# Rebalancing of input loads, the query hi/lo split and the FFN bias evacuation across engines

A Trainium2 kernel in raw Bass, reviewed for correctness before it was run.

## The reference

~~~python
import numpy as np
import jax
import jax.numpy as jnp
def _softmax(x, axis=-1):
    return jax.nn.softmax(x, axis=axis)
def _gelu(x):
    return jax.nn.gelu(x, approximate=True)
def _silu(x):
    return jax.nn.silu(x)
def _sigmoid(x):
    return jax.nn.sigmoid(x)
def _layernorm(x, axis=-1, eps=1e-05):
    m = jnp.mean(x, axis=axis, keepdims=True)
    v = jnp.var(x, axis=axis, keepdims=True)
    return (x - m) / jnp.sqrt(v + eps)
def _scatter_add(tgt, idx, src, axis=0):
    return tgt.at[idx].add(src)
def _segment_sum(src, seg, n):
    return jax.ops.segment_sum(src, seg, n)
kernel_name = 'mk_xattn_ffn_d1_seqx_r8_14cac1'
def setup_inputs(seed: int=0):
    np.random.seed(seed)
    _w = jnp.asarray
    def _rec_inputs():
        import jax
        import jax.numpy as jnp
        _rk = jax.random.key(seed)
        x = -0.0002928 + 1 * jax.random.normal(jax.random.fold_in(_rk, 1), (2, 256, 256), jnp.float32)
        _lenS = 256 - jax.random.randint(jax.random.fold_in(_rk, 7), (2,), 0, max(1, 256 // 4) + 1, jnp.int32)
        _lenS2 = 512 - jax.random.randint(jax.random.fold_in(_rk, 8), (2,), 0, max(1, 512 // 4) + 1, jnp.int32)
        _ctx_512P = jax.random.normal(jax.random.fold_in(_rk, 11), (2, 16, 64), jnp.float32)
        _ctx_512c = jax.random.dirichlet(jax.random.fold_in(_rk, 511), 0.3 * jnp.ones((16,), jnp.float32), (2, 512))
        _ctx_512t = jnp.einsum('bsk,bkd->bsd', _ctx_512c, _ctx_512P)
        _ctx_512t = _ctx_512t * jax.lax.rsqrt(jnp.mean(jnp.square(_ctx_512t)) + 1e-12) * 0.953939
        ctx_512 = 0.000227908 + 0.99994 * (_ctx_512t + 0.3 * jax.random.normal(jax.random.fold_in(_rk, 611), (2, 512, 64), jnp.float32))
        return (x, ctx_512)
    x, ctx_512 = _rec_inputs()
    def _L0_xattn_setup():
        import jax, jax.numpy as jnp
        import numpy as np
        B, S, L = (2, 128, 128)
        DIM_Q, H, K, D_C, D_CQ, R = (256, 16, 128, 64, 192, 64)
        def _rope_tables(seq_len, dim, dtype):
            inv_freq = 1.0 / 10000.0 ** (jnp.arange(0, dim, 2, dtype=dtype) / dim)
            t = jnp.arange(seq_len, dtype=dtype)
            freqs = t[:, None] * inv_freq[None, :]
            sin = jnp.repeat(jnp.sin(freqs), 2, axis=-1)
            cos = jnp.repeat(jnp.cos(freqs), 2, axis=-1)
            return (sin, cos)
        def _rotate_half(x):
            h = x.shape[-1] // 2
            return jnp.concatenate([-x[..., h:], x[..., :h]], axis=-1)
        key = jax.random.key(seed)
        ks = jax.random.split(key, 8)
        s_in = 1.0 / np.sqrt(DIM_Q)
        s_k = 1.0 / np.sqrt(K)
        s_cq = 1.0 / np.sqrt(D_CQ)
        s_c = 1.0 / np.sqrt(D_C)
        return {'hidden_q': jax.random.normal(ks[0], (B, S, DIM_Q), jnp.float32), 'kv_c': jax.random.normal(ks[1], (B, L, D_C), jnp.float32), 'Wq': jax.random.normal(ks[2], (H * K, DIM_Q), jnp.float32) * s_in, 'w_kc_q': jax.random.normal(ks[3], (H, K, D_CQ), jnp.float32) * s_k, 'w_kc_kv': jax.random.normal(ks[4], (H, K, D_C), jnp.float32) * s_k, 'W_qr': jax.random.normal(ks[5], (H, D_CQ, R), jnp.float32) * s_cq / np.sqrt(R), 'W_kr': jax.random.normal(ks[6], (H, D_C, R), jnp.float32) * s_c, 'Wo': jax.random.normal(ks[7], (DIM_Q, H * K), jnp.float32) * s_k}
    _L0_xattn_all = _L0_xattn_setup()
    _L0_xattn_in = {k: v for k, v in _L0_xattn_all.items() if k in ('Wq', 'w_kc_q', 'w_kc_kv', 'W_qr', 'W_kr', 'Wo')}
    del _L0_xattn_all
    def _L0_ffn_setup():
        import jax, jax.numpy as jnp
        import numpy as np
        NBITS = 4
        OUT_F = 256
        IN_F = 256
        def _bit_ste(w, nbits):
            step = float(2 ** nbits - 1)
            w = jnp.clip(w, -1.0, 1.0)
            return jnp.round(jnp.abs(w) * step) / step * jnp.sign(w)
        key = jax.random.key(seed)
        ks = jax.random.split(key, 6)
        ex = np.arange(NBITS - 1, -1, -1)
        exps = jnp.asarray(2.0 ** ex / (2.0 ** NBITS - 1), dtype=jnp.float32)
        inp = {'input': jax.random.normal(ks[0], (8, 256, IN_F), dtype=jnp.float32), 'pweight': jax.random.normal(ks[1], (OUT_F, IN_F, NBITS), dtype=jnp.float32), 'nweight': jax.random.normal(ks[2], (OUT_F, IN_F, NBITS), dtype=jnp.float32), 'exps': exps, 'bexps': exps, 'mask_weight': jnp.ones((NBITS,), dtype=jnp.float32), 'scale': jnp.array([0.05], dtype=jnp.float32), 'pbias': jax.random.uniform(ks[3], (OUT_F, NBITS), dtype=jnp.float32, minval=0.0, maxval=float(2 ** NBITS - 1)) // 1.0 % 2.0, 'nbias': jax.random.uniform(ks[4], (OUT_F, NBITS), dtype=jnp.float32, minval=0.0, maxval=float(2 ** NBITS - 1)) // 1.0 % 2.0, 'biasscale': jnp.array([0.05], dtype=jnp.float32)}
        return inp
    _L0_ffn_all = _L0_ffn_setup()
    _L0_ffn_in = {k: v for k, v in _L0_ffn_all.items() if k in ('pweight', 'nweight', 'exps', 'bexps', 'mask_weight', 'scale', 'pbias', 'nbias', 'biasscale')}
    del _L0_ffn_all
    return {'x': x, 'ctx_512': ctx_512, 'L0_xattn_Wq': _L0_xattn_in['Wq'], 'L0_xattn_w_kc_q': _L0_xattn_in['w_kc_q'], 'L0_xattn_w_kc_kv': _L0_xattn_in['w_kc_kv'], 'L0_xattn_W_qr': _L0_xattn_in['W_qr'], 'L0_xattn_W_kr': _L0_xattn_in['W_kr'], 'L0_xattn_Wo': _L0_xattn_in['Wo'], 'L0_ffn_pweight': _L0_ffn_in['pweight'], 'L0_ffn_nweight': _L0_ffn_in['nweight'], 'L0_ffn_exps': _L0_ffn_in['exps'], 'L0_ffn_bexps': _L0_ffn_in['bexps'], 'L0_ffn_mask_weight': _L0_ffn_in['mask_weight'], 'L0_ffn_scale': _L0_ffn_in['scale'], 'L0_ffn_pbias': _L0_ffn_in['pbias'], 'L0_ffn_nbias': _L0_ffn_in['nbias'], 'L0_ffn_biasscale': _L0_ffn_in['biasscale']}
def reference(x, ctx_512, L0_xattn_Wq, L0_xattn_w_kc_q, L0_xattn_w_kc_kv, L0_xattn_W_qr, L0_xattn_W_kr, L0_xattn_Wo, L0_ffn_pweight, L0_ffn_nweight, L0_ffn_exps, L0_ffn_bexps, L0_ffn_mask_weight, L0_ffn_scale, L0_ffn_pbias, L0_ffn_nbias, L0_ffn_biasscale):
    import jax
    import jax.numpy as jnp
    def _L0_xattn_ref(hidden_q, kv_c, Wq, w_kc_q, w_kc_kv, W_qr, W_kr, Wo):
        import jax, jax.numpy as jnp
        import numpy as np
        B, S, L = (2, 128, 128)
        DIM_Q, H, K, D_C, D_CQ, R = (256, 16, 128, 64, 192, 64)
        def _rope_tables(seq_len, dim, dtype):
            inv_freq = 1.0 / 10000.0 ** (jnp.arange(0, dim, 2, dtype=dtype) / dim)
            t = jnp.arange(seq_len, dtype=dtype)
            freqs = t[:, None] * inv_freq[None, :]
            sin = jnp.repeat(jnp.sin(freqs), 2, axis=-1)
            cos = jnp.repeat(jnp.cos(freqs), 2, axis=-1)
            return (sin, cos)
        def _rotate_half(x):
            h = x.shape[-1] // 2
            return jnp.concatenate([-x[..., h:], x[..., :h]], axis=-1)
        b, s, _ = hidden_q.shape
        l = kv_c.shape[1]
        q_hk = (hidden_q @ Wq.T).reshape(b, s, H, K)
        q_big = jnp.einsum('bshk,hkq->bshq', q_hk, w_kc_q)
        sin, cos = _rope_tables(l, D_C, kv_c.dtype)
        kv_rope = kv_c * cos[None] + _rotate_half(kv_c) * sin[None]
        q_r = jnp.einsum('bshq,hqr->bhsr', q_big, W_qr)
        k_r = jnp.einsum('bld,hdr->bhlr', kv_rope, W_kr)
        scores = jnp.einsum('bhsr,bhlr->bhsl', q_r, k_r)
        attn = jax.nn.softmax(scores, axis=-1)
        ctx_c = jnp.einsum('bhsl,bld->bhsd', attn, kv_rope)
        ctx_lat = jnp.einsum('bhsd,hkd->bshk', ctx_c, w_kc_kv)
        out = ctx_lat.reshape(b, s, H * K) @ Wo.T
        return out
    def _L0_ffn_ref(input, pweight, nweight, exps, bexps, mask_weight, scale, pbias, nbias, biasscale):
        import jax, jax.numpy as jnp
        import numpy as np
        NBITS = 4
        OUT_F = 256
        IN_F = 256
        def _bit_ste(w, nbits):
            step = float(2 ** nbits - 1)
            w = jnp.clip(w, -1.0, 1.0)
            return jnp.round(jnp.abs(w) * step) / step * jnp.sign(w)
        temp = 1.0
        mask = jax.nn.sigmoid(mask_weight)
        soft = jax.nn.sigmoid(temp * pweight) - jax.nn.sigmoid(temp * nweight)
        weight = jnp.einsum('oin,n->oi', soft, exps * mask) * scale[0]
        bias_raw = jnp.einsum('on,n->o', pbias - nbias, bexps)
        bias = _bit_ste(bias_raw, NBITS) * biasscale[0]
        return jnp.einsum('bsi,oi->bso', input, weight) + bias
    x = x + _L0_xattn_ref(_layernorm(x, axis=-1), ctx_512, L0_xattn_Wq, L0_xattn_w_kc_q, L0_xattn_w_kc_kv, L0_xattn_W_qr, L0_xattn_W_kr, L0_xattn_Wo)
    x = x + _L0_ffn_ref(_layernorm(x, axis=-1), L0_ffn_pweight, L0_ffn_nweight, L0_ffn_exps, L0_ffn_bexps, L0_ffn_mask_weight, L0_ffn_scale, L0_ffn_pbias, L0_ffn_nbias, L0_ffn_biasscale)
    return x
_drawn_inputs = setup_inputs
def setup_inputs(seed=0):
    import zlib
    import numpy as np
    out = dict(_drawn_inputs(seed))
    spreads = {'L0_ffn_mask_weight': (1.0, 0.6)}
    factors = {'L0_ffn_bexps': 5.742, 'L0_ffn_pbias': 5.432, 'L0_ffn_nbias': 5.738}
    for name, (base, spread) in spreads.items():
        noise = np.random.default_rng([zlib.crc32(name.encode()), seed]).standard_normal(out[name].shape)
        drawn = base * np.exp(spread * noise) if base else spread * noise
        out[name] = jnp.asarray(drawn.astype(out[name].dtype))
    for name, factor in factors.items():
        out[name] = (out[name] * factor).astype(out[name].dtype)
    return out
~~~

## The kernel before

This version passed the check below.

~~~python
from contextlib import ExitStack
import concourse.bass as bass
from concourse import mybir
from concourse.alu_op_type import AluOpType as ALU
import numpy as np
B, S, D = 2, 256, 256
L, DC = 512, 64
H, K, CQ, R = 16, 128, 192, 64
NB = 4
P = 128
TT = S // P
T = B * TT
LT = L // P
DT = D // P
NP = H // 2
QH = CQ // 2
BK = 32
TILES = B * 2 * TT
LAG = 3
EPS = 1e-5
LEVELS = float(2 ** NB - 1)
ROUND = 1.5 * 2.0 ** 23
N_, Q1, CT_, E_, MT_, M_, Q0 = range(7)
STEPS = 7
SLOT_OF = {N_: 0, Q1: 1, CT_: 2, E_: 3, MT_: 4, M_: 5, Q0: 6}
BANK_OF = {N_: 0, Q1: 1, CT_: 0, E_: 1, MT_: 0, M_: 1, Q0: 2}
def step_count(i, n):
    return STEPS * (i + 1) + n + 1 - CT_
def q_count(p, b):
    return step_count(p, Q1) if b else step_count(p - 1, Q0)
def tile_of(j):
    return j // (2 * TT), j % 2, j // 2 % TT
def xattn_ffn_kernel(nc, x, ctx_512, Wq, w_kc_q, w_kc_kv, W_qr, W_kr, Wo, pweight, nweight, exps, bexps,
                     mask_weight, scale, pbias, nbias, biasscale, rope_table, out):
    f32 = mybir.dt.float32
    f32r = mybir.dt.float32r
    ACT = mybir.ActivationFunctionType
    AX = mybir.AxisListType.X
    x_dram = x.rearrange("b (t p) d -> p (b t) d", p=P)
    out_dram = out.rearrange("b (t p) d -> p (b t) d", p=P)
    ctx_dram = ctx_512.rearrange("b (t p) d -> p (b t) d", p=P)
    rope_dram = rope_table.rearrange("(t p) d -> p t d", p=P)
    wq_dram = Wq.rearrange("(h k) d -> k h d", k=K)
    wk_dram = w_kc_q.rearrange("h (i r) (s j c) -> j r s (h i) c", r=BK, s=2, c=BK)
    wkv_dram = w_kc_kv.rearrange("h k d -> k h d")
    wqr_dram = W_qr.rearrange("h (s q) r -> q (h s) r", s=2)
    wo_dram = Wo.rearrange("(i r) (h j c) -> j r h i c", r=BK, j=K // BK, c=BK)
    pw_dram = pweight.rearrange("(t o) i n -> o t (i n)", o=P)
    nw_dram = nweight.rearrange("(t o) i n -> o t (i n)", o=P)
    pb_dram = pbias.rearrange("(t o) n -> o t n", o=P)
    nb_dram = nbias.rearrange("(t o) n -> o t n", o=P)
    with ExitStack() as stack:
        def sb(name, shape, dt=f32):
            return stack.enter_context(nc.sbuf_tensor(name, shape, dt))
        def bank(name):
            return stack.enter_context(nc.psum_tensor(name, [P, 512], f32))
        def sem(name):
            return stack.enter_context(nc.semaphore(name))
        x_rows = sb("x_rows", [P, T, D])
        ctx_rows = sb("ctx_rows", [P, B * LT, DC])
        cos_sin = sb("cos_sin", [P, LT, 2 * DC])
        wq = sb("wq", [P, 2, D])
        wk = sb("wk", [QH, 2, 2 * K])
        wkv = sb("wkv", [P, 2, DC])
        wqr = sb("wqr", [QH, 4, R])
        wkr = sb("wkr", [P, P])
        wo = sb("wo", [P, 2, D])
        pw = sb("pw", [P, DT, D * NB])
        nw = sb("nw", [P, DT, D * NB])
        pb = sb("pb", [P, DT, NB])
        nb = sb("nb", [P, DT, NB])
        bits = sb("bits", [P, 4, NB])
        mask_t = sb("mask_t", [P, NB])
        scales = sb("scales", [P, 2])
        ident = sb("ident", [P, P])
        warm = sb("warm", [P, 1])
        neg_half = sb("neg_half", [P, T])
        stats = sb("stats", [P, T, 6])
        moments = sb("moments", [P, T, 2])
        var_eps = sb("var_eps", [P, T])
        rstd = sb("rstd", [P, T])
        xn = sb("xn", [P, T, D])
        hq_t = sb("hq_t", [P, B, DT, S])
        rot = sb("rot", [P, B * LT, DC])
        kv = sb("kv", [P, B * LT, 2 * DC])
        k_hi = sb("k_hi", [P, B, L], f32r)
        k_lo = sb("k_lo", [P, B, L], f32r)
        wk_t = sb("wk_t", [QH, 2, 2 * K])
        wo_t = sb("wo_t", [P, 2, D])
        wkr_c = sb("wkr_c", [P, 2 * P])
        e = sb("e", [P, 2 * DC])
        m_t = sb("m_t", [P, D])
        m = sb("m", [P, DT, 2 * DC])
        q_hl = sb("q_hl", [P, 2 * B, S], f32r)
        n_all = sb("n_all", [P, NP, D])
        neg_max = sb("neg_max", [P, TILES])
        row_sum = sb("row_sum", [P, TILES])
        row_inv = sb("row_inv", [P, TILES])
        probs = sb("probs", [P, TILES, L])
        probs_t = sb("probs_t", [P, B, LT, 2, S])
        ctx_t = sb("ctx_t", [P, NP, T * P])
        w_ffn = sb("w_ffn", [P, DT, D])
        w_ffn_t = sb("w_ffn_t", [P, DT, D])
        b_raw = sb("b_raw", [P, DT])
        b_col = sb("b_col", [P, DT])
        b_rows = sb("b_rows", [P, D])
        x2 = sb("x2", [P, T, D])
        x2b = sb("x2b", [P, T, D])
        h_t = sb("h_t", [P, 2, D])
        y = sb("y", [P, T, D])
        score_bank = [bank("score0"), bank("score1")]
        trans_bank = [bank("trans0"), bank("trans1")]
        ctx_bank = bank("ctxb")
        work = [bank("work0"), bank("work1"), bank("work2")]
        ld_rope, ld_small, ld_ffn = (sem("ld_" + s) for s in ("rope", "small", "ffn"))
        ld_x, ld_ctx = ([sem(f"ld_{s}{b}") for b in range(B)] for s in ("x", "ctx"))
        ld_wq, ld_wk, ld_wkv, ld_wqr, ld_wkr, ld_wo = (
            sem("ld_" + s) for s in ("wq", "wk", "wkv", "wqr", "wkr", "wo"))
        ident_made = sem("ident_made")
        zeros_made = sem("zeros_made")
        neg_half_made = sem("neg_half_made")
        rstd_made = sem("rstd_made")
        dve_chain = sem("dve_chain")
        pool_chain = sem("pool_chain")
        act_chain = sem("act_chain")
        mask_made = sem("mask_made")
        var_made = sem("var_made")
        xn_made = sem("xn_made")
        wk_turned = sem("wk_turned")
        wo_turned = sem("wo_turned")
        hq_transposed = sem("hq_transposed")
        hq_taken = sem("hq_taken")
        kv_made = [sem(f"kv_made{b}") for b in range(B)]
        k_transposed = sem("k_transposed")
        k_hi_made = sem("k_hi_made")
        k_taken = sem("k_taken")
        work_made = sem("work_made")
        work_taken = sem("work_taken")
        q_hi_made = sem("q_hi_made")
        scored = sem("scored")
        max_made = sem("max_made")
        exp_made = sem("exp_made")
        inv_made = sem("inv_made")
        inv_seen = sem("inv_seen")
        norm_made = sem("norm_made")
        transposed = sem("transposed")
        probs_taken = sem("probs_taken")
        ctx_made = sem("ctx_made")
        ctx_taken = sem("ctx_taken")
        tanh_made = sem("tanh_made")
        ffn_w_made = sem("ffn_w_made")
        bias_made = sem("bias_made")
        ffn_w_transposed = sem("ffn_w_transposed")
        ffn_w_taken = sem("ffn_w_taken")
        bias_spread = sem("bias_spread")
        bias_taken = sem("bias_taken")
        attn_out = sem("attn_out")
        x2_made = sem("x2_made")
        h_transposed = sem("h_transposed")
        h_taken = sem("h_taken")
        ffn_out = sem("ffn_out")
        x2b_made = sem("x2b_made")
        y_made = sem("y_made")
        stored = sem("stored")
        block = stack.enter_context(nc.Block())
        @block.sync
        def _(sp):
            def pair_of(dram, p):
                return dram[:, bass.ds(2 * p, 2), :]
            def load_queries_side(p, first=False):
                if not first:
                    sp.wait_ge(wk_turned, p)
                for j in range(QH // BK):
                    sp.dma_start(wk[j * BK:j * BK + BK, :, :].rearrange("r s (i c) -> r s i c", c=BK),
                                 wk_dram[j, :, :, bass.ds(8 * p, 8), :]).then_inc(ld_wk, 16)
                if not first:
                    sp.wait_ge(work_made, step_count(p - 2, CT_))
                sp.dma_start(wqr[:], wqr_dram[:, bass.ds(4 * p, 4), :]).then_inc(ld_wqr, 16)
                if first:
                    sp.wait_ge(zeros_made, 1)
                for h in range(2):
                    sp.dma_start(wkr[64 * h:64 * h + 64, 64 * h:64 * h + 64],
                                 W_kr[bass.ds(2 * p + h, 1), :, :].rearrange("h d r -> (h d) r"))\
                      .then_inc(ld_wkr, 16)
                if not first:
                    sp.wait_ge(work_made, step_count(p - 2, MT_))
                sp.dma_start(wq[:], pair_of(wq_dram, p)).then_inc(ld_wq, 16)
            def load_values_side(p, first=False):
                if not first:
                    sp.wait_ge(wo_turned, p)
                for j in range(K // BK):
                    for h in range(2):
                        sp.dma_start(wo[j * BK:j * BK + BK, h, :].rearrange("r (i c) -> r i c", c=BK),
                                     wo_dram[j, :, bass.ds(2 * p + h, 1), :, :].rearrange("r h i c -> r (h i) c"))\
                          .then_inc(ld_wo, 16)
                if not first:
                    sp.wait_ge(work_made, step_count(p - 1, N_))
                sp.dma_start(wkv[:], pair_of(wkv_dram, p)).then_inc(ld_wkv, 16)
            load_queries_side(0, first=True)
            load_values_side(0, first=True)
            with sp.Fori(1, NP) as p:
                load_queries_side(p)
                load_values_side(p)
            for n, vec in enumerate((exps, bexps, mask_weight)):
                sp.dma_start(bits[:, n, :], vec.rearrange("(a n) -> a n", a=1).broadcast_to([P, NB]))\
                  .then_inc(ld_small, 16)
            for n, vec in enumerate((scale, biasscale)):
                sp.dma_start(scales[:, n:n + 1], vec.rearrange("(a n) -> a n", a=1).broadcast_to([P, 1]))\
                  .then_inc(ld_small, 16)
            sp.dma_start(pb[:], pb_dram).then_inc(ld_small, 16)
            sp.dma_start(nb[:], nb_dram).then_inc(ld_small, 16)
            sp.dma_start(pw[:], pw_dram).then_inc(ld_ffn, 16)
            sp.dma_start(nw[:], nw_dram).then_inc(ld_ffn, 16)
            for t in range(T):
                sp.wait_ge(y_made, t + 1)
                sp.dma_start(out_dram[:, t, :], y[:, t, :]).then_inc(stored, 16)
            sp.wait_ge(stored, 16 * T)
        def projected(t):
            return work[max(t - 1, 0)][:, (t == 1) * D:(t == 1) * D + D]
        def step_target(i, n):
            g = work[BANK_OF[n]]
            if n == N_:
                return n_all[:, bass.ds(i, 1), :].rearrange("q a d -> q (a d)"), g[:, 0:D]
            return {
                CT_: (wkr_c[:], g[:, 0:2 * P]),
                E_: (e[:], g[:, 0:2 * DC]),
                MT_: (m_t[:], g[:, 0:D]),
                M_: (m[:].rearrange("q t d -> q (t d)"), g[:, 0:D]),
            }[n]
        def rope(eng, b, sem_of, count):
            half = DC // 2
            rows = slice(b * LT, b * LT + LT)
            def chained(instruction):
                count[0] += 1
                instruction.then_inc(sem_of, 1)
                eng.wait_ge(sem_of, count[0])
            eng.wait_ge(ld_ctx[b], 16)
            eng.tensor_tensor(rot[:, rows, 0:half], ctx_rows[:, rows, half:DC], cos_sin[:, :, DC:DC + half], ALU.mult)
            chained(eng.tensor_tensor(rot[:, rows, half:DC], ctx_rows[:, rows, 0:half], cos_sin[:, :, DC + half:2 * DC], ALU.mult))
            chained(eng.tensor_tensor(ctx_rows[:, rows, :], ctx_rows[:, rows, :], cos_sin[:, :, 0:DC], ALU.mult))
            for side in range(2):
                last = eng.tensor_tensor(kv[:, rows, side * DC:side * DC + DC], ctx_rows[:, rows, :],
                                         rot[:, rows, :], ALU.add)
            last.then_inc(kv_made[b], 1)
        @block.gpsimd
        def _(pool):
            chain = [0]
            def link(instruction):
                chain[0] += 1
                instruction.then_inc(pool_chain, 1)
                pool.wait_ge(pool_chain, chain[0])
            pool.memset(wkr[:], 0.0).then_inc(zeros_made, 1)
            pool.dma_start(cos_sin[:], rope_dram).then_inc(ld_rope, 16)
            pool.dma_start(ctx_rows[:, 0:LT, :], ctx_dram[:, 0:LT, :]).then_inc(ld_ctx[0], 16)
            pool.memset(neg_half[:], -0.5).then_inc(neg_half_made, 1)
            link(pool.memset(ident[:], 0.0))
            pool.affine_select(out=ident[:], in_=ident[:], compare_op=ALU.not_equal, fill=1.0, base=0,
                               pattern=[[-1, P]], channel_multiplier=1).then_inc(ident_made, 1)
            pool.wait_ge(neg_half_made, 1)
            for b in range(B):
                pool.wait_ge(var_made, b + 1)
                pool.tensor_tensor(rstd[:, b * TT:b * TT + TT], var_eps[:, b * TT:b * TT + TT],
                                   neg_half[:, 0:TT], ALU.pow).then_inc(rstd_made, 1)
            pool.wait_ge(ld_rope, 16)
            rope(pool, 1, pool_chain, chain)
            def normalise(t, j):
                pool.wait_ge(inv_made, t + 1)
                pool.sem_inc(inv_seen, 1)
                e = probs[:, j, :]
                pool.tensor_scalar(e, e, row_inv[:, j:j + 1], 1.0, ALU.mult, ALU.mult).then_inc(norm_made, 1)
            with pool.Fori(0, NP) as i:
                for j in range(TILES):
                    normalise(TILES * i + j, j)
            def inverse_deviations(tiles, count):
                pool.wait_ge(var_made, B + count)
                pool.tensor_tensor(rstd[:, tiles], var_eps[:, tiles], neg_half[:, tiles], ALU.pow)\
                    .then_inc(rstd_made, 1)
            def residual_bias(t):
                pool.wait_ge(x2_made, t + 1)
                pool.tensor_tensor(x2b[:, t, :], x2[:, t, :], b_rows[:], ALU.add).then_inc(x2b_made, 1)
            inverse_deviations(slice(0, TT), 1)
            pool.wait_ge(bias_taken, 1)
            for t in range(TT):
                residual_bias(t)
            for t in range(TT, T):
                inverse_deviations(slice(t, t + 1), t)
            for t in range(TT, T):
                residual_bias(t)
        @block.scalar
        def _(act):
            act.dma_start(x_rows[:, 0:TT, :], x_dram[:, 0:TT, :]).then_inc(ld_x[0], 16)
            act.wait_ge(neg_half_made, 1)
            act.activation(warm[:], neg_half[:, 0:1], ACT.Exp)
            act.dma_start(x_rows[:, TT:T, :], x_dram[:, TT:T, :]).then_inc(ld_x[1], 16)
            act.dma_start(ctx_rows[:, LT:2 * LT, :], ctx_dram[:, LT:2 * LT, :]).then_inc(ld_ctx[1], 16)
            def take_step(n):
                act.wait_ge(work_made, step_count(-1, n))
                to, what = step_target(-1, n)
                act.activation(to, what, ACT.Copy).then_inc(work_taken, 1)
            def take_hq(b):
                act.wait_ge(hq_transposed, b + 1)
                act.activation(hq_t[:, b, :, :].rearrange("p t s -> p (t s)"), score_bank[b][:], ACT.Copy)\
                   .then_inc(hq_taken, 1)
            def k_high(b):
                act.wait_ge(k_transposed, b + 1)
                act.activation(k_hi[:, b, :], trans_bank[b][:], ACT.Copy).then_inc(k_hi_made, 1)
            def q_high(count, b, g):
                act.wait_ge(work_made, count)
                for h in range(2):
                    last = act.activation(q_hl[0:64, 2 * b + h, :], g[64 * h:64 * h + 64, 0:S], ACT.Copy)
                last.then_inc(q_hi_made, 1)
            def exponentials(t, j):
                act.wait_ge(max_made, t + 1)
                act.activation(probs[:, j, :], score_bank[j % 2][:], ACT.Exp, bias=neg_max[:, j:j + 1],
                               accum_out=row_sum[:, j:j + 1]).then_inc(exp_made, 1)
            def take_transposed(t, j):
                act.wait_ge(transposed, t + 1)
                b, h, tt = tile_of(j)
                act.activation(probs_t[:, b, :, h, tt * P:tt * P + P],
                               trans_bank[j % 2][:].rearrange("p (l t) -> p l t", l=LT),
                               ACT.Copy).then_inc(probs_taken, 1)
            def one_pair(i, first=False, last=False):
                for j in range(TILES):
                    if j == SLOT_OF[Q1]:
                        q_high(q_count(i, 1), 1, work[BANK_OF[Q1]])
                    exponentials(TILES * i + j, j)
                    if j >= LAG or not first:
                        take_transposed(TILES * i + j - LAG, (j - LAG) % TILES)
                    if j == SLOT_OF[Q0] and not last:
                        q_high(q_count(i + 1, 0), 0, work[BANK_OF[Q0]])
                    if first and j == 2:
                        k_high(1)
                    if last and j == 0:
                        act.wait_ge(ld_small, 16 * 7)
                        act.activation(mask_t[:], bits[:, 2, :], ACT.Tanh, scale=0.5).then_inc(mask_made, 1)
                    if last and 1 <= j <= 4:
                        if j == 1:
                            act.wait_ge(ld_ffn, 32)
                        w, ot = (pw, nw)[(j - 1) % 2], (j - 1) // 2
                        act.activation(w[:, ot, :], w[:, ot, :], ACT.Tanh, scale=0.5).then_inc(tanh_made, 1)
            take_step(CT_)
            take_step(E_)
            take_hq(0)
            take_step(MT_)
            k_high(0)
            take_step(M_)
            q_high(q_count(0, 0), 0, work[BANK_OF[Q0]])
            take_hq(1)
            one_pair(0, first=True)
            with act.Fori(1, NP - 1) as i:
                one_pair(i)
            one_pair(NP - 1, last=True)
            for j in (TILES - 3, TILES - 2):
                take_transposed(TILES * (NP - 1) + j, j)
            act.wait_ge(ffn_w_transposed, 1)
            act.activation(w_ffn_t[:].rearrange("p t d -> p (t d)"), score_bank[0][:], ACT.Copy)\
               .then_inc(ffn_w_taken, 1)
            take_transposed(TILES * NP - 1, TILES - 1)
            for t in range(T):
                act.wait_ge(h_transposed, t + 1)
                act.activation(h_t[:, t % 2, :], trans_bank[t % 2][:, 0:D], ACT.Copy).then_inc(h_taken, 1)
        @block.vector
        def _(dve):
            chain = [0]
            def link(instruction):
                chain[0] += 1
                instruction.then_inc(dve_chain, 1)
                dve.wait_ge(dve_chain, chain[0])
            def norm_stats(rows, t):
                link(dve.bn_stats(stats[:, t, :], rows[:, t, :]))
                link(dve.bn_aggr(moments[:, t, :], stats[:, t, :]))
            def norm_apply(rows, t, count):
                dve.wait_ge(rstd_made, count)
                dve.tensor_scalar(xn[:, t, :], rows[:, t, :], moments[:, t, 0:1], rstd[:, t:t + 1],
                                  ALU.subtract, ALU.mult).then_inc(xn_made, 1)
            def turn_wk(p):
                dve.wait_ge(ld_wk, 16 * (QH // BK) * (p + 1))
                dve.transpose(wk_t[:], wk[:]).then_inc(wk_turned, 1)
            def turn_wo(p):
                dve.wait_ge(ld_wo, 16 * 2 * (K // BK) * (p + 1))
                dve.transpose(wo_t[:], wo[:]).then_inc(wo_turned, 1)
            def first_stats(b):
                dve.wait_ge(ld_x[b], 16)
                for t in range(b * TT, b * TT + TT):
                    norm_stats(x_rows, t)
                dve.tensor_scalar(var_eps[:, b * TT:b * TT + TT], moments[:, b * TT:b * TT + TT, 1], EPS, None,
                                  ALU.add).then_inc(var_made, 1)
            def k_low(b):
                dve.wait_ge(k_hi_made, b + 1)
                dve.tensor_tensor(k_lo[:, b, :], trans_bank[b][:], k_hi[:, b, :].bitcast(f32),
                                  ALU.subtract).then_inc(k_taken, 1)
            first_stats(0)
            turn_wk(0)
            for t in range(TT):
                norm_apply(x_rows, t, 1)
            dve.wait_ge(ld_rope, 16)
            rope(dve, 0, dve_chain, chain)
            first_stats(1)
            for t in range(TT, T):
                norm_apply(x_rows, t, 2)
            k_low(0)
            turn_wo(0)
            def take_step(i, n):
                dve.wait_ge(work_made, step_count(i, n))
                to, what = step_target(i, n)
                dve.tensor_copy(to, what).then_inc(work_taken, 1)
            def q_low(p, b, g):
                dve.wait_ge(q_hi_made, 2 * p + b + 1)
                for h in range(2):
                    last = dve.tensor_tensor(q_hl[64:128, 2 * b + h, :], g[64 * h:64 * h + 64, 0:S],
                                             q_hl[0:64, 2 * b + h, :].bitcast(f32), ALU.subtract)
                last.then_inc(work_taken, 1)
            def maxima(t, j):
                dve.wait_ge(scored, t + 1)
                dve.tensor_reduce(neg_max[:, j:j + 1], score_bank[j % 2][:], axis=AX, op=ALU.max,
                                  negate=True).then_inc(max_made, 1)
            def inverses(t, j):
                dve.wait_ge(exp_made, t + 1)
                dve.reciprocal(row_inv[:, j:j + 1], row_sum[:, j:j + 1]).then_inc(inv_made, 1)
            def take_ctx(i, b):
                dve.wait_ge(ctx_made, B * i + b + 1)
                dve.tensor_copy(ctx_t[:, bass.ds(i, 1), b * S:b * S + S].rearrange("q a s -> q (a s)"),
                                ctx_bank[:, 0:S]).then_inc(ctx_taken, 1)
            def ffn_weights(j):
                if j == 0:
                    dve.wait_ge(mask_made, 1)
                    link(dve.tensor_scalar(bits[:, 3, :], mask_t[:], 0.5, 0.5, ALU.mult, ALU.add))
                    link(dve.tensor_tensor(bits[:, 3, :], bits[:, 3, :], bits[:, 0, :], ALU.mult))
                    link(dve.tensor_scalar(bits[:, 3, :], bits[:, 3, :], scales[:, 0:1], 0.5, ALU.mult, ALU.mult))
                if j == 1:
                    link(dve.tensor_tensor(pb[:], pb[:], nb[:], ALU.subtract))
                    for t in range(DT):
                        last = dve.tensor_tensor(pb[:, t, :], pb[:, t, :], bits[:, 1, :], ALU.mult)
                    link(last)
                    link(dve.tensor_reduce(b_raw[:], pb[:], axis=AX, op=ALU.add))
                    link(dve.tensor_scalar(b_raw[:], b_raw[:], -1.0, 1.0, ALU.max, ALU.min))
                    link(dve.tensor_scalar(b_raw[:], b_raw[:], LEVELS, ROUND, ALU.mult, ALU.add))
                    link(dve.tensor_scalar(b_raw[:], b_raw[:], -ROUND, 1.0 / LEVELS, ALU.add, ALU.mult))
                    dve.tensor_scalar(b_col[:], b_raw[:], scales[:, 1:2], None, ALU.mult).then_inc(bias_made, 1)
                if j in (3, 5):
                    ot = (j - 3) // 2
                    dve.wait_ge(tanh_made, 2 * ot + 2)
                    link(dve.tensor_tensor(pw[:, ot, :], pw[:, ot, :], nw[:, ot, :], ALU.subtract))
                if j in (4, 6):
                    ot = (j - 4) // 2
                    w_bits = pw[:, ot, :].rearrange("o (i n) -> o i n", n=NB)
                    link(dve.tensor_scalar(w_ffn[:, ot, :], w_bits[:, :, 0], bits[:, 3, 0:1], None, ALU.mult))
                    for n in range(1, NB):
                        last = dve.scalar_tensor_tensor(w_ffn[:, ot, :], w_bits[:, :, n], bits[:, 3, n:n + 1],
                                                        w_ffn[:, ot, :], ALU.mult, ALU.add)
                        if n < NB - 1:
                            link(last)
                    last.then_inc(ffn_w_made, 1)
            def one_pair(i, first=False, last=False):
                for j in range(TILES):
                    if j == 0 and not last:
                        turn_wk(i + 1)
                    maxima(TILES * i + j, j)
                    if j >= 1 or not first:
                        inverses(TILES * i + j - 1, (j - 1) % TILES)
                    if first and j == 3:
                        k_low(1)
                    if last and j == TILES - 1:
                        inverses(TILES * i + j, j)
                    if j == SLOT_OF[N_]:
                        take_step(i, N_)
                    if j == SLOT_OF[Q1]:
                        q_low(i, 1, work[BANK_OF[Q1]])
                    if not last:
                        if j == 7:
                            turn_wo(i + 1)
                        for n in range(CT_, Q0):
                            if SLOT_OF[n] == j:
                                take_step(i, n)
                        if j == SLOT_OF[Q0]:
                            q_low(i + 1, 0, work[BANK_OF[Q0]])
                    if j == LAG and not first:
                        take_ctx(i - 1, 1)
                    if j == 4 + LAG:
                        take_ctx(i, 0)
                    if last:
                        ffn_weights(j)
            q_low(0, 0, work[BANK_OF[Q0]])
            one_pair(0, first=True)
            with dve.Fori(1, NP - 1) as i:
                one_pair(i)
            one_pair(NP - 1, last=True)
            def residual(tiles):
                dve.wait_ge(attn_out, max(tiles[-1] + 1, TT))
                for t in tiles:
                    dve.tensor_tensor(x2[:, t, :], projected(t), x_rows[:, t, :], ALU.add).then_inc(x2_made, 1)
                for t in tiles:
                    dve.wait_ge(x2_made, t + 1)
                    norm_stats(x2, t)
                those = slice(tiles[0], tiles[-1] + 1)
                dve.tensor_scalar(var_eps[:, those], moments[:, those, 1], EPS, None, ALU.add).then_inc(var_made, 1)
            def take_ctx_tile(tt):
                dve.wait_ge(ctx_made, B * NP + tt)
                dve.tensor_copy(ctx_t[:, NP - 1, S + tt * P:S + tt * P + P], ctx_bank[:, tt * P:tt * P + P])\
                   .then_inc(ctx_taken, 1)
            def finish(t):
                dve.wait_ge(ffn_out, t + 1)
                dve.wait_ge(x2b_made, t + 1)
                dve.tensor_tensor(y[:, t, :], score_bank[t % 2][:, 0:D], x2b[:, t, :], ALU.add).then_inc(y_made, 1)
            residual((0, 1))
            take_ctx_tile(0)
            dve.wait_ge(bias_spread, 1)
            dve.tensor_copy(b_rows[:], score_bank[1][:, 0:D]).then_inc(bias_taken, 1)
            for t in range(TT):
                norm_apply(x2, t, B + 1)
            residual((2,))
            take_ctx_tile(1)
            norm_apply(x2, 2, B + 2)
            residual((3,))
            finish(0)
            norm_apply(x2, 3, B + 3)
            for t in range(1, T):
                finish(t)
        @block.tensor
        def _(pe):
            pe.wait_ge(ident_made, 1)
            def transpose_keys(b):
                pe.wait_ge(kv_made[b], 1)
                for lt in range(LT):
                    last = pe.transpose(trans_bank[b][:, lt * P:lt * P + P], kv[:, b * LT + lt, :], ident[:])
                last.then_inc(k_transposed, 1)
            def transpose_input(b):
                pe.wait_ge(xn_made, TT * (b + 1))
                for n in range(DT):
                    for t in range(TT):
                        last = pe.transpose(score_bank[b][:, n * S + t * P:n * S + t * P + P],
                                            xn[:, b * TT + t, n * P:n * P + P], ident[:])
                last.then_inc(hq_transposed, 1)
            def prepare(i, n, free=False):
                g = work[BANK_OF[n]]
                p = i if n == N_ else i + 1
                if n in (E_, MT_, M_):
                    pe.wait_ge(work_taken, step_count(i, n) - 1)
                elif not free:
                    pe.wait_ge(work_taken, step_count(i, n) - 2)
                if n == CT_:
                    pe.wait_ge(ld_wkr, 32 * (p + 1))
                    pe.transpose(g[:, 0:P], wkr[:], ident[:])
                    pe.wait_ge(ld_wqr, 16 * (p + 1))
                    pe.wait_ge(wk_turned, p + 1)
                    for s in range(2):
                        for h in range(2):
                            last = pe.matmul(g[64 * h:64 * h + 64, P:P + K], wqr[:, 2 * h + s, :],
                                             wk_t[:, s, h * K:h * K + K], start=(s == 0), stop=(s == 1))
                elif n == N_:
                    pe.wait_ge(ld_wkv, 16 * (p + 1))
                    pe.wait_ge(wo_turned, p + 1)
                    for h in range(2):
                        last = pe.matmul(g[64 * h:64 * h + 64, 0:D], wkv[:, h, :], wo_t[:, h, :],
                                         start=True, stop=True)
                elif n == E_:
                    last = pe.matmul(g[:, 0:2 * DC], wkr_c[:, P:2 * P], wkr_c[:, 0:P], start=True, stop=True)
                elif n == MT_:
                    pe.wait_ge(ld_wq, 16 * (p + 1))
                    for h in range(2):
                        last = pe.matmul(g[64 * h:64 * h + 64, 0:D], e[:, h * DC:h * DC + DC], wq[:, h, :],
                                         start=True, stop=True)
                elif n == M_:
                    for t in range(DT):
                        last = pe.transpose(g[:, t * P:t * P + P], m_t[:, t * P:t * P + P], ident[:])
                last.then_inc(work_made, 1)
            def queries(p, b, n):
                pe.wait_ge(work_taken, step_count(p - 1, M_))
                for t in range(DT):
                    last = pe.matmul(work[BANK_OF[n]][:, 0:S], m[:, t, :], hq_t[:, b, t, :],
                                     start=(t == 0), stop=(t == DT - 1))
                last.then_inc(work_made, 1)
            def scores(i, t, j):
                b, h, tt = tile_of(j)
                if j % (2 * TT) == 0:
                    pe.wait_ge(work_taken, q_count(i, b))
                pe.wait_ge(exp_made, t - 1)
                q = q_hl[:, 2 * b + h, tt * P:tt * P + P]
                pe.matmul(score_bank[j % 2][:], q, k_hi[:, b, :], start=True, stop=False)
                pe.matmul(score_bank[j % 2][:], q, k_lo[:, b, :], start=False, stop=True).then_inc(scored, 1)
            def transpose_probs(t, j, fresh=False):
                pe.wait_ge(norm_made, t + 1)
                if not fresh:
                    pe.wait_ge(probs_taken, t - 1)
                for lt in range(LT):
                    last = pe.transpose(trans_bank[j % 2][:, lt * P:lt * P + P],
                                        probs[:, j, lt * P:lt * P + P], ident[:])
                last.then_inc(transposed, 1)
            def contexts(i, b, fresh=False):
                pe.wait_ge(probs_taken, TILES * i + 2 * TT * (b + 1))
                if not fresh:
                    pe.wait_ge(ctx_taken, B * i + b)
                for lt in range(LT):
                    for h in range(2):
                        last = pe.matmul(ctx_bank[64 * h:64 * h + 64, 0:S],
                                         kv[:, b * LT + lt, h * DC:h * DC + DC], probs_t[:, b, lt, h, :],
                                         start=(lt == 0), stop=(lt == LT - 1))
                last.then_inc(ctx_made, 1)
            def one_pair(i, first=False, last=False):
                for j in range(TILES):
                    t = TILES * i + j
                    if first and j in (0, 2 * TT):
                        pe.wait_ge(k_taken, j // (2 * TT) + 1)
                    if first and j < 2:
                        scores_first(j)
                    else:
                        scores(i, t, j)
                    if j == SLOT_OF[N_]:
                        prepare(i, N_)
                    if j == SLOT_OF[Q1]:
                        queries(i, 1, Q1)
                    if first and j == 2:
                        transpose_keys(1)
                    if not last:
                        for n in range(CT_, Q0):
                            if SLOT_OF[n] == j:
                                prepare(i, n)
                    if j >= LAG or not first:
                        transpose_probs(t - LAG, (j - LAG) % TILES, fresh=first and j < LAG + 2)
                    if not last and j == SLOT_OF[Q0]:
                        queries(i + 1, 0, Q0)
                    if last and j >= 2:
                        if j == 2:
                            pe.wait_ge(work_taken, q_count(i, 1))
                        for p in ((0,), (1,), (2,), (3,), (4, 5), (6,))[j - 2]:
                            for t_q in range(T):
                                project(t_q, p)
                    if j == LAG and not first:
                        contexts(i - 1, 1)
                    if j == 4 + LAG:
                        contexts(i, 0, fresh=first)
            def last_contexts(tt):
                pe.wait_ge(probs_taken, TILES * (NP - 1) + 2 * TT + 2 * (tt + 1))
                pe.wait_ge(ctx_taken, B * NP - 1 + tt)
                for lt in range(LT):
                    for h in range(2):
                        last = pe.matmul(ctx_bank[64 * h:64 * h + 64, tt * P:tt * P + P],
                                         kv[:, LT + lt, h * DC:h * DC + DC], probs_t[:, 1, lt, h, tt * P:tt * P + P],
                                         start=(lt == 0), stop=(lt == LT - 1))
                last.then_inc(ctx_made, 1)
            def scores_first(j):
                pe.wait_ge(hq_taken, j + 1)
                if j == 0:
                    pe.wait_ge(work_taken, q_count(0, 0))
                b, h, tt = tile_of(j)
                q = q_hl[:, 2 * b + h, tt * P:tt * P + P]
                pe.matmul(score_bank[j][:], q, k_hi[:, 0, :], start=True, stop=False)
                pe.matmul(score_bank[j][:], q, k_lo[:, 0, :], start=False, stop=True).then_inc(scored, 1)
            def project(t, p):
                last = pe.matmul(projected(t), ctx_t[:, p, t * P:t * P + P], n_all[:, p, :],
                                 start=(p == 0 and t != 1), stop=(p == NP - 1), skip_group_check=True)
                if p == NP - 1:
                    last.then_inc(attn_out, 1)
            prepare(-1, CT_, free=True)
            prepare(-1, E_)
            transpose_input(0)
            prepare(-1, MT_)
            transpose_keys(0)
            prepare(-1, M_)
            transpose_input(1)
            pe.wait_ge(hq_taken, 1)
            queries(0, 0, Q0)
            one_pair(0, first=True)
            with pe.Fori(1, NP - 1) as i:
                one_pair(i)
            one_pair(NP - 1, last=True)
            def transpose_hidden(t):
                pe.wait_ge(xn_made, T + t + 1)
                if t >= 2:
                    pe.wait_ge(h_taken, t - 1)
                for n in range(DT):
                    last = pe.transpose(trans_bank[t % 2][:, n * P:n * P + P], xn[:, t, n * P:n * P + P], ident[:])
                last.then_inc(h_transposed, 1)
            def ffn(t):
                pe.wait_ge(h_taken, t + 1)
                if t >= 2:
                    pe.wait_ge(y_made, t - 1)
                for n in range(DT):
                    last = pe.matmul(score_bank[t % 2][:, 0:D], h_t[:, t % 2, n * P:n * P + P], w_ffn_t[:, n, :],
                                     start=(n == 0), stop=(n == DT - 1))
                last.then_inc(ffn_out, 1)
            transpose_probs(TILES * NP - 3, TILES - 3)
            pe.wait_ge(ctx_taken, B * NP - 1)
            for t in range(TT):
                project(t, NP - 1)
            transpose_probs(TILES * NP - 2, TILES - 2)
            pe.wait_ge(ffn_w_made, DT)
            pe.wait_ge(exp_made, TILES * NP)
            for it in range(DT):
                for ot in range(DT):
                    last = pe.transpose(score_bank[0][:, it * D + ot * P:it * D + ot * P + P],
                                        w_ffn[:, ot, it * P:it * P + P], ident[:])
            last.then_inc(ffn_w_transposed, 1)
            last_contexts(0)
            transpose_probs(TILES * NP - 1, TILES - 1)
            pe.wait_ge(bias_made, 1)
            for ot in range(DT):
                last = pe.matmul(score_bank[1][:, ot * P:ot * P + P], b_col[:, ot:ot + 1].broadcast_to([P, P]),
                                 ident[:], start=True, stop=True)
            last.then_inc(bias_spread, 1)
            pe.wait_ge(ctx_taken, B * NP)
            project(2, NP - 1)
            last_contexts(1)
            for t in range(TT):
                transpose_hidden(t)
            pe.wait_ge(ctx_taken, B * NP + 1)
            project(3, NP - 1)
            pe.wait_ge(ffn_w_taken, 1)
            ffn(0)
            pe.wait_ge(bias_taken, 1)
            ffn(1)
            for t in range(TT, T):
                transpose_hidden(t)
                ffn(t)
_INS = ["x", "ctx_512", "L0_xattn_Wq", "L0_xattn_w_kc_q", "L0_xattn_w_kc_kv", "L0_xattn_W_qr", "L0_xattn_W_kr",
        "L0_xattn_Wo", "L0_ffn_pweight", "L0_ffn_nweight", "L0_ffn_exps", "L0_ffn_bexps", "L0_ffn_mask_weight",
        "L0_ffn_scale", "L0_ffn_pbias", "L0_ffn_nbias", "L0_ffn_biasscale"]
def rope_table():
    f = np.float32
    inv_freq = f(1.0) / np.power(10000.0, np.arange(0, DC, 2) / DC).astype(f)
    angle = np.arange(L, dtype=f)[:, None] * inv_freq[None, :]
    sin = np.repeat(np.sin(angle), 2, axis=-1)
    cos = np.repeat(np.cos(angle), 2, axis=-1)
    sin[:, :DC // 2] = -sin[:, :DC // 2]
    return np.concatenate([cos, sin], axis=-1).astype(f)
def kernel(**inputs):
    import concourse.bacc as _bacc
    from concourse.bass_utils import run_bass_kernel_spmd as _run
    nc = _bacc.Bacc("TRN2", target_bir_lowering=False, num_devices=1)
    given = [(name, np.ascontiguousarray(inputs[name])) for name in _INS] + [("rope_table", rope_table())]
    arrays, args = {}, []
    for name, a in given:
        arrays[f"in_{name}_dram"] = a
        args.append(nc.dram_tensor(f"in_{name}_dram", a.shape, mybir.dt.from_np(a.dtype), kind="ExternalInput").ap())
    args.append(nc.dram_tensor("out_0_dram", (B, S, D), mybir.dt.float32, kind="ExternalOutput").ap())
    xattn_ffn_kernel(nc, *args)
    r = _run(nc, [arrays], core_ids=[0])
    return r.results[0]["out_0_dram"]
~~~

## The change

The change shortens the start and the tail of the kernel. The second halves of `x_rows` and `ctx_rows` are loaded from the SP queue instead of ACT, `wkr` is fetched before `wqr` in the order PE consumes them, and ACT takes the `M_` step before `k_high(0)`. The query split signals after each head half, so VectorE can compute the low part of head 0 while ScalarE is still rounding head 1. In the tail, the copy of the spread bias into `b_rows` moves from VectorE to ScalarE.

~~~diff
--- before.py
+++ after.py
@@ -172,17 +172,17 @@
                     sp.wait_ge(wk_turned, p)
                 for j in range(QH // BK):
                     sp.dma_start(wk[j * BK:j * BK + BK, :, :].rearrange("r s (i c) -> r s i c", c=BK),
                                  wk_dram[j, :, :, bass.ds(8 * p, 8), :]).then_inc(ld_wk, 16)
-                if not first:
-                    sp.wait_ge(work_made, step_count(p - 2, CT_))
-                sp.dma_start(wqr[:], wqr_dram[:, bass.ds(4 * p, 4), :]).then_inc(ld_wqr, 16)
                 if first:
                     sp.wait_ge(zeros_made, 1)
+                else:
+                    sp.wait_ge(work_made, step_count(p - 2, CT_))
                 for h in range(2):
                     sp.dma_start(wkr[64 * h:64 * h + 64, 64 * h:64 * h + 64],
                                  W_kr[bass.ds(2 * p + h, 1), :, :].rearrange("h d r -> (h d) r"))\
                       .then_inc(ld_wkr, 16)
+                sp.dma_start(wqr[:], wqr_dram[:, bass.ds(4 * p, 4), :]).then_inc(ld_wqr, 16)
                 if not first:
                     sp.wait_ge(work_made, step_count(p - 2, MT_))
                 sp.dma_start(wq[:], pair_of(wq_dram, p)).then_inc(ld_wq, 16)
             def load_values_side(p, first=False):
@@ -196,8 +196,10 @@
                 if not first:
                     sp.wait_ge(work_made, step_count(p - 1, N_))
                 sp.dma_start(wkv[:], pair_of(wkv_dram, p)).then_inc(ld_wkv, 16)
             load_queries_side(0, first=True)
+            sp.dma_start(x_rows[:, TT:T, :], x_dram[:, TT:T, :]).then_inc(ld_x[1], 16)
+            sp.dma_start(ctx_rows[:, LT:2 * LT, :], ctx_dram[:, LT:2 * LT, :]).then_inc(ld_ctx[1], 16)
             load_values_side(0, first=True)
             with sp.Fori(1, NP) as p:
                 load_queries_side(p)
                 load_values_side(p)
@@ -290,10 +292,8 @@
         def _(act):
             act.dma_start(x_rows[:, 0:TT, :], x_dram[:, 0:TT, :]).then_inc(ld_x[0], 16)
             act.wait_ge(neg_half_made, 1)
             act.activation(warm[:], neg_half[:, 0:1], ACT.Exp)
-            act.dma_start(x_rows[:, TT:T, :], x_dram[:, TT:T, :]).then_inc(ld_x[1], 16)
-            act.dma_start(ctx_rows[:, LT:2 * LT, :], ctx_dram[:, LT:2 * LT, :]).then_inc(ld_ctx[1], 16)
             def take_step(n):
                 act.wait_ge(work_made, step_count(-1, n))
                 to, what = step_target(-1, n)
                 act.activation(to, what, ACT.Copy).then_inc(work_taken, 1)
@@ -306,10 +306,10 @@
                 act.activation(k_hi[:, b, :], trans_bank[b][:], ACT.Copy).then_inc(k_hi_made, 1)
             def q_high(count, b, g):
                 act.wait_ge(work_made, count)
                 for h in range(2):
-                    last = act.activation(q_hl[0:64, 2 * b + h, :], g[64 * h:64 * h + 64, 0:S], ACT.Copy)
-                last.then_inc(q_hi_made, 1)
+                    act.activation(q_hl[0:64, 2 * b + h, :], g[64 * h:64 * h + 64, 0:S], ACT.Copy)\
+                       .then_inc(q_hi_made, 1)
             def exponentials(t, j):
                 act.wait_ge(max_made, t + 1)
                 act.activation(probs[:, j, :], score_bank[j % 2][:], ACT.Exp, bias=neg_max[:, j:j + 1],
                                accum_out=row_sum[:, j:j + 1]).then_inc(exp_made, 1)
@@ -341,10 +341,10 @@
             take_step(CT_)
             take_step(E_)
             take_hq(0)
             take_step(MT_)
+            take_step(M_)
             k_high(0)
-            take_step(M_)
             q_high(q_count(0, 0), 0, work[BANK_OF[Q0]])
             take_hq(1)
             one_pair(0, first=True)
             with act.Fori(1, NP - 1) as i:
@@ -355,8 +355,10 @@
             act.wait_ge(ffn_w_transposed, 1)
             act.activation(w_ffn_t[:].rearrange("p t d -> p (t d)"), score_bank[0][:], ACT.Copy)\
                .then_inc(ffn_w_taken, 1)
             take_transposed(TILES * NP - 1, TILES - 1)
+            act.wait_ge(bias_spread, 1)
+            act.activation(b_rows[:], score_bank[1][:, 0:D], ACT.Copy).then_inc(bias_taken, 1)
             for t in range(T):
                 act.wait_ge(h_transposed, t + 1)
                 act.activation(h_t[:, t % 2, :], trans_bank[t % 2][:, 0:D], ACT.Copy).then_inc(h_taken, 1)
         @block.vector
@@ -404,10 +406,10 @@
                 dve.wait_ge(work_made, step_count(i, n))
                 to, what = step_target(i, n)
                 dve.tensor_copy(to, what).then_inc(work_taken, 1)
             def q_low(p, b, g):
-                dve.wait_ge(q_hi_made, 2 * p + b + 1)
                 for h in range(2):
+                    dve.wait_ge(q_hi_made, 4 * p + 2 * b + h + 1)
                     last = dve.tensor_tensor(q_hl[64:128, 2 * b + h, :], g[64 * h:64 * h + 64, 0:S],
                                              q_hl[0:64, 2 * b + h, :].bitcast(f32), ALU.subtract)
                 last.then_inc(work_taken, 1)
             def maxima(t, j):
@@ -503,10 +505,8 @@
                 dve.wait_ge(x2b_made, t + 1)
                 dve.tensor_tensor(y[:, t, :], score_bank[t % 2][:, 0:D], x2b[:, t, :], ALU.add).then_inc(y_made, 1)
             residual((0, 1))
             take_ctx_tile(0)
-            dve.wait_ge(bias_spread, 1)
-            dve.tensor_copy(b_rows[:], score_bank[1][:, 0:D]).then_inc(bias_taken, 1)
             for t in range(TT):
                 norm_apply(x2, t, B + 1)
             residual((2,))
             take_ctx_tile(1)
~~~

## The check

The check is the build for the chip, then a run in the instruction-level simulator with its race detector on. The run must end, and the outputs must be finite and agree with the reference within bounds. The ways it can end:

A. it passes
B. a data race: two accesses to the same memory (SBUF, PSUM or DRAM) that nothing orders, a PSUM bank conflict among them
C. a semaphore race: a wait that different increments can meet, or an increment or clear that is not ordered with a wait and can change what the wait sees
D. deadlock or hang: instructions wait on each other for ever, whether the build finds the cycle, the simulator stops, or the run times out
E. NaN or inf turns up in an output or on the way
F. wrong values: finite, but they differ from the reference by more than the check allows
G. a read of memory that was never written or still holds another tile's data, or an access out of bounds
H. the build refuses the kernel: no space, an operand or instruction that the hardware rules do not allow, or a check of the builder such as low-precision accumulation
I. the chip stops the program with an error

## The review, before the run

**Query split, the riskiest place.** `q_high` now increments `q_hi_made` after each of its two activations, and `q_low` waits for `4 * p + 2 * b + h + 1`.
- ACT calls it in the order (0,0), (0,1), (1,0), and so on up to (7,1), which gives counts 1–2, 3–4, 5–6 up to 31–32.
- For p=1, b=0 the waits are 5 and 6. For p=7, b=1 they are 31 and 32. Every wait names exactly one ACT increment, inside the `Fori` as well.
- In SBUF, DVE's h=0 instruction reads `q_hl[0:64, 2b]` and writes `q_hl[64:128, 2b]`. ACT may at that moment write `q_hl[0:64, 2b+1]`. These bytes are disjoint.
- `work_taken` still comes after DVE's h=1 instruction, which waited for ACT's second half. PE's `scores`, and its reuse of the work bank, therefore stay ordered after both engines.

**PSUM in the same place.** DVE can now read `g[0:64, 0:S]` while ACT reads `g[64:128, 0:S]` of the same bank. Nothing orders these two reads.
- The Trainium skill's PSUM page puts a collision at bank × 32-partition quadrant, counts read against read, and reports different quadrants of one bank as clean.
- Here h=0 covers quadrants 0–1 and h=1 covers quadrants 2–3, so the footprints never share a quadrant.
- A detector that works on whole banks would object. This spot deserves the least trust.

**Bias evacuation.** PE writes `score_bank[1]` after `bias_made` and after `exp_made` has reached `TILES * NP`, so the last softmax read of that bank is done.
- ACT waits for `bias_spread`, copies 256 columns and increments `bias_taken`. Pool reads `b_rows` after `bias_taken`, and PE overwrites the bank in `ffn(1)` after the same wait.
- There is still one increment and the same two waiters.
- The copy is fp32 to fp32, like the existing `w_ffn_t` copy.

**Deadlock in the tail.** ACT reaches the bias wait after `take_transposed(TILES * NP - 1, ...)`.
- PE issues that transpose and then the bias matmul before it needs any `h_taken`. The bias matmul needs only `bias_made`, from the last pair at j=1.
- Pool waits for `bias_taken` before `inverse_deviations` for tiles 2 and 3, and DVE's `norm_apply(x2, 2, B + 2)` waits for that of tile 2. ACT's bias copy needs nothing from that part of DVE, so there is no cycle.
- The removed DVE wait for `bias_spread` guarded only the bank read. `norm_apply` still waits for `rstd_made`, and `take_ctx_tile(1)` for `ctx_made`.

**Swap of `take_step(M_)` and `k_high(0)`.** PE's order is MT_, `transpose_keys(0)`, M_.
- M_ needs `work_taken` at 3, which `take_step(MT_)` supplies, and does not need `k_hi_made`.
- DVE's `k_low(0)` waits a little longer, but everything M_ needs from DVE (`wk_turned`, the first `xn_made` increments, `kv_made[0]`) precedes it.
- The first `work_taken` counts stay CT_, E_, MT_, M_, then Q0 from `q_low`.

**Weight loads.** SP waits for `step_count(p - 2, CT_)` before `wkr`, and `wqr` follows in program order. Both are last read by that CT_ step, so neither is overwritten early. In the first trip `zeros_made` still precedes the `wkr` blocks. PE waits for `ld_wkr` and `ld_wqr` separately at unchanged totals.

**Moved input loads.** `x_rows[:, TT:T]` and `ctx_rows[:, LT:2*LT]` each have one DMA and one dedicated semaphore. `first_stats(1)` and Pool's `rope` still wait for 16. SP's only wait ahead of them is `zeros_made`, set by Pool's first instruction, so no cycle arises and no read comes before its load.

**Build and numerics.** No tile, shape, dtype or activation function is new. `4 * p` in a wait is the same kind of loop expression as the existing counts. The arithmetic is unchanged, apart from which engine copies the bias.

Chances: A 0.80, B 0.12, C 0.02, D 0.02, E 0.005, F 0.015, G 0.01, H 0.005, I 0.005.

Forecast: A.

## The result

The version passed the check.

## Which parts matter

Each of these was run through the same check:

- the change without its part at lines 176 to 181 (from `if not first:`) of the kernel before: failed with a data race ("RaceCondition: Single-core race (core 0) / WRITE(wqr) without proper synchronization with prior op WRITE(wqr) that updates ld_wqr to 16, but this WRITE only waited on ld_wqr >= 0. Both are SDMA packets (numbered per (queue, engine) ring, over the whole run, in the order their producers registered them): prior is packets on HWDGE queue of SP (qSPDynamicHW) engines 0,1,2,3,4,5,6,7,8,9,10,11,12,13,14,15 (#3 on engine 0); current is packets on HWDGE queue of SP (qSPDynamicHW) engines 0,1,2,3,4,5,6,7,8,9,10,11,12,13,14,15 (#6 on engine 0): same ring (engine 0")
- the change without its part at lines 185 to 200 (from `if not first:`) of the kernel before: deadlocked ("DeadlockException: Deadlock detected! / simulate(): machine quiescent with 30 timeline(s) still parked — deadlock: /   core 0 I-1425: parked on SemWait { wait: SyncWait { sync_type: semaphore, id: 132, ant_name: Some("work_made"), wait_mode: sem_ge_reg, wait_value: None, wait_reg: Some("SP_tmp_95") }, receive_overhead_ns: 0 }")
- the change without its part at lines 294 to 295 (from `act.dma_start(x_rows[:, TT:T, :], x_dram[:, TT:T, :]).then_inc(ld_x[1]`) of the kernel before: failed with a data race ("RaceCondition: Single-core race (core 0) / WRITE(x_rows) without proper synchronization with prior op WRITE(x_rows) that updates ld_x1 to 16, but this WRITE only waited on ld_x1 >= 0. Both are SDMA packets (numbered per (queue, engine) ring, over the whole run, in the order their producers registered them): prior is packets on HWDGE queue of Activation (qActDynamicHW) engines 0,1,2,3,4,5,6,7,8,9,10,11,12,13,14,15 (#1 on engine 0); current is packets on HWDGE queue of SP (qSPDynamicHW) engines 0,1,2,3,4,5,6,7,8,9,10,11,12,13,14,15 (#7 on engine 0): differ")

## Why

The version passed. The three runs with a part left out cover only the moved loads. The query split, the `take_step(M_)` / `k_high(0)` swap and the bias copy rest on the code and on the pass of the whole version.

**Query split.** `q_high` increments `q_hi_made` once per activation, so each call adds two. Before call (p, b) there have been `2 * p + b` calls, so half h is increment `4 * p + 2 * b + h + 1`, which is the wait in `q_low`.
- Call (0,1) gives counts 3 and 4. The old formula `2 * p + b + 1` would wait there for 2, which call (0,0) already supplies, and DVE could read `q_hl[0:64, 2 * b + h, :]` before ACT writes it. Dropping `+ h` would leave the second half open in the same way (both not run).
- `work_taken` is still incremented by DVE's h=1 subtraction, which waited for ACT's second half. PE's `scores` and the next writer of the work bank are therefore held until both engines have finished.
- ACT's next rewrite of `q_hl` is held too. Before `queries(i, 1, Q1)`, PE waits for `step_count(i - 1, M_)` = 7i + 4, and the previous `q_low` for b=1 was count 7i. For `queries(i + 1, 0, Q0)` the wait is 7i + 11 and the previous count was 7i + 5.

**One PSUM bank, two engines.** DVE may now read `g[0:64, 0:S]` while ACT reads `g[64:128, 0:S]`. They use different 32-partition quadrants, and the detector did not object. The Trainium skill's PSUM page reports a conflict per bank and quadrant.

**Weight loads.** `wkr` and `wqr` both follow the wait on `step_count(p - 2, CT_)`, the step that reads them last.
- With the old `wqr` load kept as well, the detector reports WRITE(wqr) against WRITE(wqr), #3 and #6. In the first call these count out as three `wk` loads (#0–2), the old `wqr` (#3), two `wkr` (#4–5) and the new `wqr` (#6).
- If the `else` wait were lost, nothing on SP would hold the `wkr` load behind the CT_ step (not run).

**Missing loads.** Without the part at lines 185 to 200, neither the new `wqr` load nor the two moved loads exist.
- SP issues its first-call loads, passes `wk_turned` at p = 1 and reaches a wait on `work_made`, whose first value in the loop is `step_count(-1, CT_)` = 1.
- PE is in `prepare(-1, CT_)` at `pe.wait_ge(ld_wqr, 16 * (p + 1))`, before the matmul that would increment `work_made`.
- So SP waits for PE, and PE waits for a load that no line issues. The message shows a parked `work_made` wait with register `SP_tmp_95`. The exact wait line and PE's place are read from the code. The absent `ld_x[1]` and `ld_ctx[1]` loads would stop DVE and Pool as well, and the run does not separate these causes.

**Moved inputs.** With the ACT loads kept beside the SP loads, the second half of `x_rows` is written twice and the detector reports it: #1 on the ACT queue, #7 on SP. SP's count fits: three `wk`, two `wkr`, `wqr`, `wq`, then `x_rows`. Having one load per semaphore is what makes the wait for 16 mean that this data has landed.

**M_ swap.** M_ needs `work_taken` at 3, which CT_, E_ and MT_ supply. `k_hi_made` is not in that chain, so ACT may take M_ first.

**Bias copy.** PE issues the bias matmul before any wait on `h_taken`, so ACT can wait for `bias_spread` before its `h_t` copies. `bias_taken` still guards both Pool's read of `b_rows` and `ffn(1)`. Had the copy been placed after the four `h_t` copies, PE would stop on `bias_taken` just before `ffn(1)`, ahead of the `transpose_hidden` of tile 2 that ACT would need (not run).

The evidence does not settle whether the two PSUM reads overlapped in simulated time, or whether the version is faster.

## On a chip

The simulator pass does not show that ScalarE and VectorE can read two halves of one PSUM bank at once on silicon without an error. The Trainium skill's PSUM page supports it: it reports that pairs of engines on different quadrants of one bank ran clean on trn2. No chip run or timing of this kernel is shown.

## The review in hindsight

The forecast was right. The deciding step was the count in the query split: "For p=1, b=0 the waits are 5 and 6", together with the footprint check "h=0 covers quadrants 0–1 and h=1 covers quadrants 2–3". The first closes the semaphore question on every trip. The second closes the new pair of PSUM reads that no semaphore orders.

The review named that pair as the least trusted place and gave most of its doubt to a race, 0.12. The detector did not object to it. The runs with a part left out did not touch this place, so they neither confirm nor weaken that reasoning.

The moved loads were also read correctly. "one DMA and one dedicated semaphore" is the property that the run with the doubled `x_rows` load loses, and "SP's only wait ahead of them is `zeros_made`" rules out a cycle.

There is one small gap. The review checks PE's reads of `q_hl` and the reuse of the work bank, but it does not count out ACT's rewrite of `q_hl[0:64]` on the next trip against DVE's read of the previous values. The code closes it through the `work_taken` wait in `queries`, at 7i + 4 against 7i and 7i + 11 against 7i + 5.

## What to carry to other kernels

When a load is moved between places or queues, check that exactly one copy remains for each semaphore target. In the runs above a second copy raced with the first, and a set of removed loads deadlocked the kernel. When one semaphore increment is split into several, recompute every wait from the number of increments before it, inside the loop as well as on the first trip. When the split lets two engines into one PSUM bank, compare their footprints by 32-partition quadrant, the unit of conflict cited above.
